# A predicated copy from `ps_x` into `pay` added at the end of the Vector engine's table set-up

A Trainium2 kernel in raw Bass, reviewed for correctness before it was run.

## The reference

~~~python
import numpy as np
import jax
import jax.numpy as jnp
def _softmax(x, axis=-1):
    return jax.nn.softmax(x, axis=axis)
def _gelu(x):
    return jax.nn.gelu(x, approximate=True)
def _silu(x):
    return jax.nn.silu(x)
def _sigmoid(x):
    return jax.nn.sigmoid(x)
def _layernorm(x, axis=-1, eps=1e-05):
    m = jnp.mean(x, axis=axis, keepdims=True)
    v = jnp.var(x, axis=axis, keepdims=True)
    return (x - m) / jnp.sqrt(v + eps)
def _scatter_add(tgt, idx, src, axis=0):
    return tgt.at[idx].add(src)
def _segment_sum(src, seg, n):
    return jax.ops.segment_sum(src, seg, n)
kernel_name = 'mk_gnn_resnorm_d2_gnn_r8_fd6dff'
def setup_inputs(seed: int=0):
    np.random.seed(seed)
    _w = jnp.asarray
    def _rec_inputs():
        import jax
        import jax.numpy as jnp
        _gk = jax.random.key(seed)
        x = -0.0009044 + 1 * jax.random.normal(jax.random.fold_in(_gk, 1), (12500, 16), jnp.float32)
        src = jax.random.randint(jax.random.fold_in(_gk, 2), (400000,), 0, 12500, jnp.int32)
        dst = jax.random.randint(jax.random.fold_in(_gk, 3), (400000,), 0, 12500, jnp.int32)
        _o = jnp.argsort(dst, stable=True)
        src = src[_o]
        dst = dst[_o]
        edge_attr_16 = 0.000189758 + 1.00013 * jax.random.normal(jax.random.fold_in(_gk, 11), (400000, 16), jnp.float32)
        edge_attr_2 = jax.random.uniform(jax.random.fold_in(_gk, 12), (400000, 2), jnp.float32, 0.0, 1)
        return (x, src, dst, edge_attr_16, edge_attr_2)
    x, src, dst, edge_attr_16, edge_attr_2 = _rec_inputs()
    def _L0_gnn_setup():
        import jax, jax.numpy as jnp
        import numpy as np
        N_NODES = 12500
        N_EDGES = 400000
        N_CH = 16
        DT_MIN, DT_MAX = (0.01, 2.0)
        EPS = 1e-06
        key = jax.random.key(seed)
        k1, k2, k3 = jax.random.split(key, 3)
        u = jax.random.normal(k1, (N_NODES, N_CH), dtype=jnp.float32)
        edge_index = jax.random.randint(k2, (2, N_EDGES), 0, N_NODES, dtype=jnp.int64)
        edge_attr = jax.random.uniform(k3, (N_EDGES, 2), dtype=jnp.float32)
        dt = jnp.full((1,), 0.2, dtype=jnp.float32)
        g = jnp.full((1,), 9.81, dtype=jnp.float32)
        return {'u': u, 'edge_index': edge_index, 'edge_attr': edge_attr, 'dt': dt, 'g': g}
    _L0_gnn_all = _L0_gnn_setup()
    _L0_gnn_in = {k: v for k, v in _L0_gnn_all.items() if k in ('dt', 'g')}
    del _L0_gnn_all
    def _L1_gnn_setup():
        import jax, jax.numpy as jnp
        import numpy as np
        N_NODES = 12500
        N_EDGES = 400000
        D_FEAT = 16
        key = jax.random.key(seed)
        k1, k2, k3 = jax.random.split(key, 3)
        x = jax.random.normal(k1, (N_NODES, D_FEAT), dtype=jnp.float32)
        edge_index = jax.random.randint(k2, (2, N_EDGES), 0, N_NODES, dtype=jnp.int64)
        edge_attr = jax.random.normal(k3, (N_EDGES, D_FEAT), dtype=jnp.float32)
        return {'x': x, 'edge_index': edge_index, 'edge_attr': edge_attr}
    _L1_gnn_all = _L1_gnn_setup()
    _L1_gnn_in = {k: v for k, v in _L1_gnn_all.items() if k in ()}
    del _L1_gnn_all
    return {'x': x, 'src': src, 'dst': dst, 'edge_attr_16': edge_attr_16, 'edge_attr_2': edge_attr_2, 'L0_gnn_dt': _L0_gnn_in['dt'], 'L0_gnn_g': _L0_gnn_in['g']}
def reference(x, src, dst, edge_attr_16, edge_attr_2, L0_gnn_dt, L0_gnn_g):
    import jax
    import jax.numpy as jnp
    def _L0_gnn_ref(u, edge_index, edge_attr, dt, g):
        import jax, jax.numpy as jnp
        import numpy as np
        N_NODES = 12500
        N_EDGES = 400000
        N_CH = 16
        DT_MIN, DT_MAX = (0.01, 2.0)
        EPS = 1e-06
        src, dst = (edge_index[0], edge_index[1])
        N = u.shape[0]
        dx = jnp.maximum(edge_attr[:, 0], EPS)
        inv_dx = 1.0 / dx
        slope_e = edge_attr[:, 1] * inv_dx
        diff = (u[dst] - u[src]) * inv_dx[:, None]
        d1 = jax.ops.segment_sum(diff, dst, num_segments=N) - jax.ops.segment_sum(diff, src, num_segments=N)
        slope_edge = jnp.broadcast_to(slope_e[:, None], (slope_e.shape[0], u.shape[1]))
        S = jax.ops.segment_sum(slope_edge, dst, num_segments=N)
        dt_c = jnp.clip(dt, DT_MIN, DT_MAX)
        u_next = u - dt_c * (u * d1 + g * S)
        return u_next
    def _L1_gnn_ref(x, edge_index, edge_attr):
        import jax, jax.numpy as jnp
        import numpy as np
        N_NODES = 12500
        N_EDGES = 400000
        D_FEAT = 16
        nb_node = x.shape[0]
        dst = edge_index[1]
        sums = jax.ops.segment_sum(edge_attr, dst, num_segments=nb_node)
        counts = jax.ops.segment_sum(jnp.ones((edge_attr.shape[0],), dtype=edge_attr.dtype), dst, num_segments=nb_node)
        denom = jnp.where(counts > 0, counts, jnp.ones_like(counts))
        return sums / denom[:, None]
    edge_index = jnp.stack([src, dst])
    x = _layernorm(x + _L0_gnn_ref(x, edge_index, edge_attr_2, L0_gnn_dt, L0_gnn_g), axis=-1)
    x = _layernorm(x + _L1_gnn_ref(x, edge_index, edge_attr_16), axis=-1)
    return x
_drawn_inputs = setup_inputs
def setup_inputs(seed=0):
    import zlib
    import numpy as np
    out = dict(_drawn_inputs(seed))
    spreads = {}
    factors = {}
    for name, (base, spread) in spreads.items():
        noise = np.random.default_rng([zlib.crc32(name.encode()), seed]).standard_normal(out[name].shape)
        drawn = base * np.exp(spread * noise) if base else spread * noise
        out[name] = jnp.asarray(drawn.astype(out[name].dtype))
    for name, factor in factors.items():
        out[name] = (out[name] * factor).astype(out[name].dtype)
    return out
~~~

## The kernel before

This version passed the check below.

Parts that the change does not touch are left out, as marked.

~~~python
import concourse.bass as bass
from concourse import mybir
from contextlib import ExitStack
def gnn_kernel(nc, x, src, dst, edge_attr_16, edge_attr_2, dt_in, g_in, out):
    f32, bf16, f16, i32 = mybir.dt.float32, mybir.dt.bfloat16, mybir.dt.float16, mybir.dt.int32
    ALU = mybir.AluOpType
    ACT = mybir.ActivationFunctionType
    AX = mybir.AxisListType.X
    ds = bass.ds
    P = 128
    NODES, F = x.shape
    EDGES = src.shape[0]
    J = 25
    CH = P * J
    C = EDGES // CH
    assert C * CH == EDGES and C % 2 == 1 and C <= P and C >= 7
    LO = P // F
    HI = -(-NODES // LO)
    HB = -(-HI // 32) * 8
    HCOL = 4 * HB
    LASTB = HI - 3 * HB
    HOT = 3 * HB + -(-LASTB // 4) * 4
    assert 0 < LASTB <= HB and HOT <= HCOL
    WIN = 112
    PWIN = 64
    JA = 13
    PARTS = [(0, JA), (JA, J)]
    SPL = 3
    HLV = 2
    V = 2 * F + 2
    ONE = V - 1
    PADN = NODES + 140
    XR = 125
    XC = NODES // XR
    HT = -(-HI // P)
    FULLH = NODES // LO // P
    SIXTEENS = XR // 16 * 16
    RING, LEAD = 13, 12
    assert XR == C
    assert NODES <= 1 << 14 and WIN == 16 * 7 and PWIN == 1 << 6
    FAR = 1 << 15
    EPS = 1e-5
    xparts_d = nc.dram_tensor("xparts_d", [PADN, SPL * F], bf16, kind="Internal").ap()
    rel_d = nc.dram_tensor("rel_d", [C, CH], f16, kind="Internal").ap()
# ... lines 45 to 49 left out
    with ctx:
        def sb(name, shape, dt):
            return ctx.enter_context(nc.sbuf_tensor(name, shape, dt))
        def pb(name, shape, dt):
            return ctx.enter_context(nc.psum_tensor(name, shape, dt))
        def sem(name):
            return ctx.enter_context(nc.semaphore(name))
# ... lines 57 to 76 left out
        SPREAD = J * HLV * LO * F
# ... lines 78 to 84 left out
        PARTW = SPL * V
# ... lines 86 to 95 left out
        col_h = sb("col_h", [P, HCOL], f16)
        col_i = sb("col_i", [P, P], i32)
        col_f = sb("col_f", [P, P], f32)
        row_i = sb("row_i", [P, 1], i32)
# ... lines 100 to 120 left out
        QS = 8
        stage_tab = sb("stage_tab", [1, (C + 1) * QS], i32)
        gdt = sb("gdt", [P, 4], f32)
        ps_src = pb("ps_src", [P, 4, 512], f32)
        ps_x = pb("ps_x", [P, 3, 512], f32)
        ps_w = pb("ps_w", [P, 512], f32)
        PER = 10
        PAY0 = P // 2
        assert PAY0 + J * (F + 1) <= 512
        pay = ps_w[:, PAY0:PAY0 + J * (F + 1)].rearrange("p (j v) -> p j v", v=F + 1)
        x_dst = pay[:, :, 0:F]
        scaled = ps_x[:, 1, 0:J * F].rearrange("p (j f) -> p j f", f=F)
        left = ps_x[:, 2, 0:J * (F + 1)].rearrange("p (j v) -> p j v", v=F + 1)
        TPB = 512 * 4 // (P * 2)
        turned = ps_x[:, :, :].rearrange("p q n -> p (q n)").bitcast(bf16).rearrange("p (j e) -> p j e", e=P)
        turned_last = ps_w[:, 0:P // 2].bitcast(bf16)
        further_node = fin_mem[:, :].bitcast(bf16)[:, 0:J * P].rearrange("p (j e) -> p j e", e=P)
        x_rows = dst_sum[0:XR, 0:XC * F]
        x_rest = dst_sum[0:XR, XC * F:2 * XC * F].rearrange("p (n f) -> p n f", f=F)
        CLEAR = (2 * XC * F, 2 * XC * F + CH)
# ... lines 141 to 220 left out
        PAIRS = (C - 3) // 2
        def bc(ap, axis, n):
            u = ap.unsqueeze(axis)
            shape = list(u.shape)
# ... lines 225 to 236 left out
        HALF = LO // 2
        turned_src = ps_src[:, :, :].rearrange("p q (h m) -> p (q h) m", m=P)
        def fin_bank(h, half):
            return [ps_x[:, 0, :], ps_x[:, 1, :], ps_x[:, 2, :], ps_w][h % 2 * 2 + half]
        big = fin_mem
        NF = HT * P
# ... lines 243 to 255 left out
        TURN_AT, PART_AT = 3, 7
        TAIL = NODES * F - FULLH * P * P
        TROW, TCOL = TAIL // P, TAIL % P
        SUM_AT, ROWS_AT = 11, 6
        BANK_AT = ROWS_AT + PER // 2
        FIVES = J // 5
        EARLY = 3
        LATE_AT = {2: 1, 3: 1, 8: 2}
        PIECES = {2: ["x_of_dst"], 3: ["x_in", "rel2"], 4: ["dst_hot"], 5: ["diff"], 6: ["attr_left", "dst_hot"], 7: ["pay", "lo"],
                  8: ["dst_hot"], 9: ["scale", "dst_hot"], 10: ["scaled", "attr_parts"], 11: ["left", "dst_hot"], 12: ["parts"], 14: ["dst_rel"],
                  15: ["spread"], 16: ["spread"], 18: ["spread"], 19: ["spread"], 22: ["spread"], 23: ["spread"], 24: ["slope"]}
        FIRST_PIECES = {0: ["dst_rel", "slope"]}
        SECOND_PIECES = {0: ["attr_left", "rel2"] + ["dst_hot"] * 5 + ["attr_parts", "dst_rel", "x_of_dst", "x_in", "lo", "diff", "pay", "scale", "scaled", "left", "parts",
                            "slope"] + ["spread"] * 6}
        FIRST_HALF = ["dst_rel", "slope"]
        A_STEPS, B_STEPS, W_STEPS = 2, 21, 3
        NSTEP = A_STEPS + B_STEPS + W_STEPS
        HOTS_FREE, HOTS_READY = 5, 2
# ... lines 274 to 363 left out
        def _(pool):
            nc.gpsimd.iota(col_i[:, :], pattern=[[1, P]], base=0, channel_multiplier=0).then_inc(gi_done, 1)
            nc.gpsimd.iota(row_i[:, :], pattern=[[0, 1]], base=0, channel_multiplier=1).then_inc(gi_done, 1)
            nc.gpsimd.iota(col_h[:, :], pattern=[[1, HCOL]], base=0, channel_multiplier=0,
# ... lines 368 to 381 left out
            AHEAD, GROUP = 10, 5
# ... lines 383 to 389 left out
            nc.gpsimd.tensor_tensor(attr.rearrange("p h (l f) -> p (h l) f", f=F),
                                    sum_f.rearrange("p h l v -> p (h l) v")[:, :, F + 1:2 * F + 1],
                                    bc(stat[:, 2 * HT * LO:3 * HT * LO], 2, F), ALU.mult).then_inc(attr_ready, 1)
        @block.scalar
        def _(act):
# ... lines 395 to 426 left out
            def finish(n, k, b, first=False):
# ... lines 428 to 430 left out
                if isinstance(n, int) and n == 0:
                    act.wait_ge(lo_ready, 1)
                    nc.scalar.copy(lo_rows[:, :, :, :], bc(lo_hot[:, :, :], 3, F)).then_inc(lo_rows_ready, 1)
                act.wait_ge(pay_ready, n + 1)
                nc.scalar.copy(parts[:, :, 0, 0:F + 1], pay[:, :, :]).then_inc(part0_ready, 1)
                act.wait_ge(scaled_ready, n + 1)
                if not (isinstance(n, int) and n == 0):
# ... lines 438 to 441 left out
                if not (isinstance(n, int) and n == 0):
                    act.wait_ge(lo_ready, n + 1)
                    nc.scalar.copy(lo_rows[:, :, :, :], bc(lo_hot[:, :, :], 3, F)).then_inc(lo_rows_ready, 1)
            def attr_parts(m, k, b, first=False):
                act.wait_ge(a16_loaded[b], k * 32 + 32)
# ... lines 447 to 491 left out
        def _(pe):
# ... lines 493 to 496 left out
            for part in range(2):
                nc.tensor.matmul(ps_x[0:1, 0, part * P:part * P + C], part_lim[0:C, part:part + 1], ident[0:C, 0:C], start=True, stop=True)
            for t in range(3):
                last = nc.tensor.matmul(ps_x[:, 1, t * P:t * P + C], ones[0:C, :], base_diag[0:C, t, 0:C], start=True, stop=True)
            last.then_inc(tab_sum, 1)
            pe.wait_ge(gi_done, 3)
# ... lines 503 to 508 left out
            def take_row(nodes, window, j):
                return nc.tensor.matmul(ps_x[:, j // PER, (j % PER) * SPL * F:(j % PER + 1) * SPL * F],
                                        nodes[0:WIN, j, :], window, start=True, stop=True)
            def take_rows(nodes, window):
# ... lines 513 to 540 left out
                pe.wait_ge(dst_hot_ready, 1)
                pe.wait_ge(parts_ready, 1)
                for j in range(J):
                    last = take_sum(j)
                last.then_inc(win_sum_ready, 1)
                further_sums(further_span(pe, 0, sum_tab))
            def further_sums(span):
                def more(g, first):
                    pe.wait_ge(more_dhot, g + 1)
                    further_sum().then_inc(more_sum, 1)
                further_in(pe, span, more)
            def first_matmul(out_bank, weights, moving, stop):
                return nc.tensor.matmul(out_bank, weights, moving, start=False, stop=stop)
            def matmul_again(out_bank, weights, moving, stop):
                return nc.tensor.add_instruction(mybir.InstMatmult(
                    name=nc.get_next_instruction_name(), engine=pe.engine, start_tensor_calc=False, stop_tensor_calc=stop,
                    tile_size=(P, P), tile_position=(0, 0), ldweights=False,
                    ins=[pe.lower_ap(moving), pe.lower_ap(weights)], outs=[pe.lower_ap(out_bank)]))
            def tile(c, j, stop, does_sums, does_rows):
                if j % HOTS_READY == 0:
                    pe.wait_ge(hi_hot_ready, c * J + j + min(HOTS_READY, J - j))
                for k in range(HLV):
                    weights = spread[:, j, k, :, :].rearrange("p l f -> p (l f)")
                    for q in range(4):
                        wide = HB if q < 3 else LASTB
                        last = (matmul_again if q else first_matmul)(ps_src[:, q, 0:wide], weights, hi_hot[:, slot(j), q * HB:q * HB + wide],
                                                                     stop and k == HLV - 1)
                    if k == HLV - 1:
                        last.then_inc(hi_hot_free, 1)
                    first, count = (0, 1) if k == 0 else (1, 2)
                    for s in range((j - SUM_AT) * 3 + first, (j - SUM_AT) * 3 + first + count):
                        if does_sums and 0 <= s < J:
                            one = take_sum(s)
                            if s == J - 1:
                                one.then_inc(win_sum_ready, 1)
                    r = (j - ROWS_AT) * 2 + k
                    if does_rows and 0 <= r < J:
                        one = take_row(node_of_dst, xwin[0:WIN, :], r)
                        if r == J - 1:
                            one.then_inc(x_dst_ready, 1)
            def turn_sums(h):
                n = min(P, HCOL - h * P)
                if h == 0:
                    pe.wait_ge(win_added, C)
                if h >= 2:
                    pe.wait_ge(fin_free, h - 1)
                for l in range(LO):
                    last = nc.tensor.transpose(fin_bank(h, l // HALF)[0:n, (l % HALF) * SPL * V:(l % HALF + 1) * SPL * V],
                                               dst_sum[0:SPL * V, h * P * LO + l:h * P * LO + l + (n - 1) * LO + 1:LO],
                                               ident[0:SPL * V, 0:SPL * V])
                last.then_inc(fin_dst, 1)
            def stage(c, finish, begin):
                if finish:
                    further_rows(c + 1)
                    span = further_span(pe, c + 1, sum_tab)
                for j in range(J):
                    if j % 5 == 0:
                        pe.wait_ge(spread_ready, c * FIVES + (j // 5 + 1))
                    if j == SUM_AT and finish:
                        pe.wait_ge(dst_hot_ready, c + 2)
                        pe.wait_ge(parts_ready, c + 2)
                        pe.wait_ge(win_added, c + 1)
                    if j == ROWS_AT and begin:
                        pe.wait_ge(win_loaded, c * 16 + 48)
                        pe.wait_ge(node_hot_ready, c + 3)
                        pe.wait_ge(x_dst_added, c + 2)
                    if j == BANK_AT and begin:
                        pe.wait_ge(parts_ready, c + 2)
                    tile(c, j, not finish and j == J - 1, finish, begin)
                    if j == SUM_AT + (J - 1) // 3 and finish:
                        further_sums(span)
                    if not finish and 0 <= j - TURN_AT < HT:
                        turn_sums(j - TURN_AT)
            pe.wait_ge(tables_ready, 1)
            x_of_dst(0)
            further_rows(0)
            pe.wait_ge(x_dst_added, 1)
            pe.wait_ge(parts_ready, 1)
            x_of_dst(1)
            window_sums_first()
            with pe.Fori(0, C - 2) as i:
                stage(i, True, True)
            stage(C - 2, True, False)
            stage(C - 1, False, False)
            nc.tensor.matmul(ps_w[0:1, 0:1], ident[:, 0:1], ident[:, 0:1], start=True, stop=True).then_inc(src_done, 1)
            for h in range(HT):
                n = min(P, HCOL - h * P)
                q = (h * P + n - 1) // HB
                pe.wait_ge(src_in[0], q // 2 + 1)
                if q:
                    pe.wait_ge(src_in[1], (q + 1) // 2)
                nc.tensor.transpose(turned_src[0:n, h if h < H2 else h + 8 - H2, :], src_t[:, h * P:h * P + n], ident[:, :]).then_inc(fin_ps, 1)
        @block.vector
        def _(dve):
            v = nc.vector
            count = [0]
            def step(ins):
                count[0] += 1
                ins.then_inc(dve_step, 1)
            def settle(base=0):
                dve.wait_ge(dve_step, base + count[0])
            v.memset(zeros[:, :], 0.0).then_inc(zeros_ready, 1)
            step(v.memset(ones[:, :], 1.0))
            v.memset(top[:, :], 0.0).then_inc(hi_hot_free, LEAD)
            v.memset(x_fin[:, FULLH, :], 0.0).then_inc(x_fin_clear, 1)
            step(v.memset(lim[:, :], 0.0))
            step(v.memset(stage_tab[:, :], 0))
            v.memset(dx[:, :], 0.0).then_inc(more_x, 1)
            v.memset(w[:, :], 0.0).then_inc(more_a, 1)
            v.memset(more_rel[:, :], 0.0).then_inc(more_b, 1)
            step(v.memset(parts_mem[:, :], 0.0))
            dve.wait_ge(gi_done, 3)
            step(v.tensor_copy(col_f[:, :], col_i[:, :]))
            step(v.tensor_copy(row_f[:, :], row_i[:, :]))
            v.tensor_scalar(row_neg[:, :], row_i[:, :], -1.0, None, ALU.mult).then_inc(row_neg_ready, 1)
            settle()
            step(v.memset(lim[:, 3:4], EPS))
            step(v.memset(parts[:, :, 0, ONE:ONE + 1], 1.0))
            step(v.tensor_scalar(ident[:, :], col_f[:, :], row_f[:, 0:1], None, ALU.is_equal))
            step(v.tensor_scalar(ident_b[:, :], col_f[:, :], row_f[:, 0:1], None, ALU.is_equal))
            step(v.tensor_scalar(before[:, :], col_f[:, :], row_f[:, 0:1], None, ALU.is_gt))
            settle()
            xr = x_rows.rearrange("p (n f) -> p n f", f=F)
            dve.wait_ge(x_loaded, 32)
            dve.wait_ge(xpart0_ready, 1)
            v.tensor_tensor(x_rest, xr, x_split[:, :, 0, :], ALU.subtract).then_inc(xrest_ready, 1)
            dve.wait_ge(dst_all_loaded, 32)
            for part, (lo, hi) in enumerate(PARTS):
                step(v.tensor_reduce(part_lim[0:C, part:part + 1], dst_all[:, lo * P:hi * P], AX, ALU.min))
            settle()
            step(v.tensor_tensor(lim[0:C, 0:1], part_lim[0:C, 0:1], part_lim[0:C, 1:2], ALU.min))
            dve.wait_ge(xrest_ready, 1)
            dve.wait_ge(xpart1_ready, 1)
            v.tensor_tensor(x_split[:, :, 2, :], x_rest, x_split[:, :, 1, :], ALU.subtract).then_inc(xparts_ready, 1)
            settle()
            for part, (lo, hi) in enumerate(PARTS):
                v.tensor_scalar(rel_split[:, lo * P:hi * P].rearrange("c (j p) -> c j p", p=P),
                                dst_all[:, lo * P:hi * P].rearrange("c (p j) -> c j p", p=P),
                                lim[0:C, 0:1], None, ALU.subtract).then_inc(rel_ready, 1)
            for part, (lo, hi) in enumerate(PARTS):
                v.tensor_reduce(part_lim[0:C, 2 + part:3 + part], dst_all[:, lo * P:hi * P], AX, ALU.max).then_inc(dst_max_ready, 1)
            step(v.tensor_scalar(part_off[0:C, :], part_lim[0:C, 0:2], lim[0:C, 0:1], None, ALU.subtract))
            step(v.tensor_scalar(base_diag[0:C, 0, 0:C], ident[0:C, 0:C], lim[0:C, 0:1], None, ALU.mult))
            dve.wait_ge(dst_max_ready, 2)
            step(v.tensor_tensor(lim[0:C, 1:2], part_lim[0:C, 2:3], part_lim[0:C, 3:4], ALU.max))
            step(v.tensor_tensor(part_i[0:C, :], part_lim[0:C, 2:4], part_lim[0:C, 0:2], ALU.subtract))
            settle()
            for part in range(2):
                step(v.tensor_scalar(base_diag[0:C, 1 + part, 0:C], ident[0:C, 0:C], part_off[0:C, part:part + 1], None, ALU.mult))
            step(v.tensor_tensor(more_i[0:C, 0:1], lim[0:C, 1:2], lim[0:C, 0:1], ALU.subtract))
            step(v.tensor_tensor(part_i[0:C, 0:1], part_i[0:C, 0:1], part_i[0:C, 1:2], ALU.max))
            settle()
            step(v.tensor_single_scalar(more_i[0:C, 1:2], more_i[0:C, 0:1], 4, ALU.arith_shift_right))
            step(v.tensor_single_scalar(part_i[0:C, 1:2], part_i[0:C, 0:1], PWIN.bit_length() - 1, ALU.arith_shift_right))
            settle()
            step(v.tensor_single_scalar(more_i[0:C, 0:1], more_i[0:C, 1:2], 9363, ALU.mult))
            step(v.tensor_single_scalar(part_i[0:C, 0:1], part_i[0:C, 1:2], 1, ALU.min))
            settle()
            step(v.tensor_single_scalar(more_i[0:C, 1:2], more_i[0:C, 0:1], 16, ALU.arith_shift_right))
            settle()
            step(v.tensor_single_scalar(more_i[0:C, 2:3], more_i[0:C, 1:2], 1, ALU.add))
            step(v.tensor_copy(more_f[0:C, 0:1], more_i[0:C, 1:2]))
            settle()
            v.tensor_tensor(more_f[0:C, 1:2], more_i[0:C, 2:3], part_i[0:C, 0:1], ALU.mult).then_inc(tab_sum, 1)
            dve.wait_ge(tab_sum, 2)
            by_stage = stage_tab[:, :].rearrange("o (s q) -> o q s", q=QS)
            for part in range(2):
                step(v.tensor_copy(by_stage[:, 5 + part, 1:C + 1], ps_x[0:1, 0, part * P:part * P + C]))
            step(v.tensor_copy(base_tab[0:1, 0:C], ps_w[0:1, 0:C]))
            step(v.tensor_copy(more_tab[0:1, 0:C + 1], ps_w[0:1, P:P + C + 1]))
            step(v.tensor_copy(sum_tab[0:1, 0:C + 1], ps_w[0:1, 2 * P:2 * P + C + 1]))
            settle()
            v.tensor_copy(bases_all[:, :, 0:C], ps_x[:, 1, 0:3 * P].rearrange("p (t c) -> p t c", c=P)[:, :, 0:C]).then_inc(tables_ready, 1)
            dve.wait_ge(tables_ready, 1)
            step(v.tensor_copy(by_stage[:, 0, 1:C + 1], sum_tab[0:1, 0:C]))
            step(v.tensor_copy(by_stage[:, 1, 0:C + 1], sum_tab[0:1, 0:C + 1]))
            step(v.tensor_copy(by_stage[:, 2, 0:C + 1], more_tab[0:1, 0:C + 1]))
            step(v.tensor_copy(by_stage[:, 3, 0:C], more_tab[0:1, 1:C + 1]))
            step(v.tensor_copy(by_stage[:, 4, 1:C + 1], base_tab[0:1, 0:C]))
            settle()
            start = count[0]
            def x_dst_add(out_t):
                for q in range(3):
                    n = min(PER, J - q * PER)
                    yield v.tensor_reduce(out_t[:, q * PER:q * PER + n, :],
                                          ps_x[:, q, 0:n * SPL * F].rearrange("p (j k f) -> p j f k", k=SPL, f=F), AX, ALU.add)
            done = {}
            COUNTS = (1 << 14) - 1
            assert C * (NODES // WIN + 1) <= COUNTS
            def load_stage(s):
                sums_first, sums_last, rows_first, rows_last, base, base_a, base_b = nc.values_load_multi_w_load_instructions(
                    stage_tab[0:1, ds(s * QS, QS - 1)], engines=[dve.engine])[1]
                done["window"] = (sums_first & COUNTS, sums_last & COUNTS)
                done["span"] = (rows_first & COUNTS, rows_last & COUNTS)
                done["base"] = base
                done["part_bases"] = (base_a, base_b)
            def finish(n, k, b, piece, base_step):
                def settle_here(mark=None):
                    dve.wait_ge(dve_step, base_step + (count[0] if mark is None else done[mark]))
                if piece == "x_of_dst":
                    if isinstance(n, int) and n == 0:
                        load_stage(n)
                    span = done["span"]
                    dve.wait_ge(x_dst_ready, n + 1)
                    dve.wait_ge(dst_rel_ready, n + 1)
                    if not (isinstance(n, int) and n == 0):
                        dve.wait_ge(win_added, n)
                    for ins in x_dst_add(x_dst):
                        step(ins)
                    if "window_rel" in done:
                        settle_here("window_rel")
                    step(v.tensor_scalar(more_rel[:, :], dst_rel[:, b, :], 0.0, None, ALU.add))
                    done["x"] = count[0]
                    def more(g, first):
                        settle_here()
                        dve.wait_ge(more_a, g * 5 + 1)
                        v.tensor_scalar(more_rel[:, :], more_rel[:, :], float(-WIN), None, ALU.add).then_inc(more_a, 1)
                        dve.wait_ge(more_a, g * 5 + 2)
                        v.tensor_tensor(more_node[:, :, :], bc(more_rel[:, :], 2, WIN), bc(col_f[:, 0:WIN], 1, J), ALU.is_equal).then_inc(more_hot, 1)
                        dve.wait_ge(more_x, g + 2)
                        for ins in x_dst_add(x_dst_more):
                            ins.then_inc(more_a, 1)
                        dve.wait_ge(more_a, g * 5 + 5)
                        v.tensor_tensor(x_dst[:, :, :], x_dst[:, :, :], x_dst_more[:, :, :], ALU.add).then_inc(more_a, 1)
                    further_in(dve, span, more)
                if piece == "attr_parts":
                    dve.wait_ge(attr_left_ready, n + 1)
                    dve.wait_ge(attr1_ready, n + 1)
                    v.tensor_tensor(parts[:, :, 2, F + 1:2 * F + 1], attr_rest[:, :, :], parts[:, :, 1, F + 1:2 * F + 1], ALU.subtract)
                if piece == "lo":
                    if isinstance(n, int) and n == 0:
                        dve.wait_ge(src_loaded[0], 32)
                    step(v.tensor_single_scalar(lo_i[:, :], src_i[:, b, :], LO - 1, ALU.bitwise_and))
                    step(v.tensor_single_scalar(hi_i[:, :], src_i[:, b, :], LO.bit_length() - 1, ALU.logical_shift_right))
                    settle_here()
                    step(v.tensor_copy(hi_f[:, b, :], hi_i[:, :]))
                    v.tensor_tensor(lo_hot[:, :, :], bc(lo_i[:, :], 2, LO), bc(col_i[:, 0:LO], 1, J), ALU.is_equal).then_inc(lo_ready, 1)
                if piece == "x_in":
                    settle_here("x")
                    dve.wait_ge(more_a, done["span"][1] * 5 + 1)
                    dve.sem_inc(x_dst_added, 1)
                if piece == "diff":
                    dve.wait_ge(slope_ready, n + 1)
                    step(v.tensor_copy(pay[:, :, F], slope[:, :]))
                    dve.wait_ge(gathered[b], (k + 1) * 16 * J)
                    xs = x_src[:, b, :].rearrange("p (j f) -> p j f", f=F)
                    step(v.tensor_tensor(x_dst[:, :, :], x_dst[:, :, :], xs, ALU.subtract))
                if piece == "pay":
                    settle_here()
                    v.tensor_tensor(pay[:, :, 0:F], x_dst, bc(w[:, :], 2, F), ALU.mult).then_inc(pay_ready, 1)
                if piece == "scale":
                    dve.wait_ge(part0_ready, n + 1)
                    step(v.tensor_reduce(top[:, :], pay[:, :, 0:F], AX, ALU.max, apply_absolute_value=True))
                    settle_here()
                    step(v.tensor_single_scalar(top[:, :].bitcast(i32), top[:, :].bitcast(i32), 0x7F800000, ALU.bitwise_and))
                    settle_here()
                    step(v.tensor_scalar(top[:, :].bitcast(i32), top[:, :].bitcast(i32), float(15 << 23), None, ALU.max))
                    settle_here()
                    step(v.tensor_scalar(unscale[:, :].bitcast(i32), top[:, :].bitcast(i32), -1.0, float(268 << 23), ALU.mult, ALU.add))
                    done["unscale"] = count[0]
                    step(v.tensor_scalar(scale[:, b, :].bitcast(i32), top[:, :].bitcast(i32), float(-(14 << 23)), None, ALU.add))
                if piece == "scaled":
                    settle_here("unscale")
                    v.tensor_tensor(scaled, pay[:, :, 0:F], bc(unscale[:, :], 2, F), ALU.mult).then_inc(scaled_ready, 1)
                if piece == "left":
                    dve.wait_ge(part0_ready, n + 1)
                    v.tensor_tensor(left, pay, parts[:, :, 0, 0:F + 1], ALU.subtract).then_inc(left_ready, 1)
                if piece == "parts":
                    dve.wait_ge(scaled_ready, n + 1)
                    dve.wait_ge(half0_ready, n + 1)
                    step(v.tensor_tensor(halves[:, :, 1, :], scaled, halves[:, :, 0, :], ALU.subtract))
                    done["half1"] = count[0]
                    settle_here()
                    dve.wait_ge(left_ready, n + 1)
                    dve.wait_ge(part1_ready, n + 1)
                    v.tensor_tensor(parts[:, :, 2, 0:F + 1], left, parts[:, :, 1, 0:F + 1], ALU.subtract).then_inc(parts_ready, 1)
                if piece == "rel2":
                    dve.wait_ge(dst_rel_ready, n + 1)
                    for part, (lo, hi) in enumerate(PARTS):
                        step(v.tensor_scalar(dst_rel2[:, lo:hi, :], bc(dst_rel[:, b, lo:hi], 2, 2), bases_all[:, 1 + part, ds(n, 1)], None, ALU.subtract))
                    done["rel2"] = count[0]
                if piece == "dst_hot":
                    at = done.setdefault(piece, 0)
                    done[piece] += 1
                    five = slice(at * 5, at * 5 + 5)
                    if at == 0:
                        settle_here("rel2")
                        if not (isinstance(n, int) and n == 0):
                            dve.wait_ge(win_sum_ready, n)
                    ins = v.tensor_tensor(dst_of_node[:, five, :].rearrange("p j (n t) -> p j n t", t=2),
                                          bc(col_h[:, 0:PWIN].rearrange("p (n t) -> p n t", t=2), 1, 5),
                                          bc(dst_rel2[:, five, :], 2, PWIN // 2), ALU.is_equal)
                    if at == FIVES - 1:
                        ins.then_inc(dst_hot_ready, 1)
                    else:
                        step(ins)
                if piece == "spread":
                    at = done.setdefault(piece, 0)
                    done[piece] += 1
                    if at == 0:
                        settle_here("half1")
                        dve.wait_ge(lo_rows_ready, n + 1)
                    spread_half(n, at // 2, at % 2)
                if piece == "attr_left":
                    attr_left(n, b)
            def attr_left(m, b):
                dve.wait_ge(attr0_ready, m + 1)
                v.tensor_tensor(attr_rest[:, :, :], a16[:, b, :].rearrange("p (j f) -> p j f", f=F),
                                parts[:, :, 0, F + 1:2 * F + 1], ALU.subtract).then_inc(attr_left_ready, 1)
            def add_window(n, b, base_step):
                span = done["window"]
                base = nc.s_assert_within(done["base"], 0, NODES - 1,
                                          skip_runtime_bounds_check_because="it is the least dst of a chunk")
                dve.wait_ge(win_sum_ready, n + 1)
                if not (isinstance(n, int) and n == 0):
                    dve.wait_ge(win_added, n)
                win_a, win_b = [dst_sum[0:PARTW, ds(nc.s_assert_within(part_base, 0, NODES - 1,
                                                                       skip_runtime_bounds_check_because="it is the least dst of a part"), PWIN)]
                                for part_base in done["part_bases"]]
                step(v.tensor_tensor(win_a, win_a, ps_w[0:PARTW, 0:PWIN], ALU.add))
                step(v.tensor_scalar(far[:, :], dst_rel2[:, :, 0], float(PWIN), float(FAR), ALU.is_lt, ALU.mult))
                dve.wait_ge(dve_step, base_step + count[0])
                v.tensor_tensor(win_b, win_b, ps_w[0:PARTW, PWIN:2 * PWIN], ALU.add).then_inc(win_added, 1)
                step(v.tensor_tensor(more_rel[:, :], dst_rel[:, b, :], far[:, :], ALU.add))
                def more(g, first):
                    dve.wait_ge(dve_step, base_step + count[0])
                    dve.wait_ge(win_added, n + 1)
                    dve.wait_ge(more_b, g * 2 + 1)
                    v.tensor_tensor(more_node[:, :, :], bc(more_rel[:, :], 2, WIN), bc(col_f[:, 0:WIN], 1, J), ALU.is_equal).then_inc(more_dhot, 1)
                    dve.wait_ge(more_dhot, g + 1)
                    v.tensor_scalar(more_rel[:, :], more_rel[:, :], float(-WIN), None, ALU.add).then_inc(more_b, 1)
                    dve.wait_ge(more_sum, g + 1)
                    wn = dst_sum[0:PARTW, ds(later(base, g, first, 0), WIN)]
                    v.tensor_tensor(wn, wn, ps_w[0:PARTW, 0:WIN], ALU.add).then_inc(more_b, 1)
                further_in(dve, span, more)
                dve.wait_ge(more_b, span[1] * 2 + 1)
                dve.sem_inc(window_done, 1)
            def spread_half(n, five, q):
                if q == 0 and isinstance(n, int) and n == 0:
                    dve.wait_ge(xparts_stored, 64)
                elif q == 0:
                    dve.wait_ge(hi_hot_free, n * J + (five * 5 + 5 + LEAD - J))
                tiles = slice(five * 5, five * 5 + 5)
                ins = v.tensor_tensor(spread[:, tiles, q, :, :], lo_rows[:, tiles, :, :], bc(halves[:, tiles, q, :], 2, LO), ALU.mult)
                if q == HLV - 1:
                    ins.then_inc(spread_ready, 1)
            def begin(m, k, b, piece, base_step):
                if piece == "dst_rel":
                    dve.wait_ge(dst_loaded[b], k * 32 + 32)
                    v.tensor_scalar(dst_rel[:, b, :], dst_i[:, b, :], base_all[:, ds(m, 1)], None, ALU.subtract).then_inc(dst_rel_ready, 1)
                if piece == "slope":
                    dve.wait_ge(a2_loaded[b], k * 32 + 32)
                    step(v.tensor_scalar(dx[:, :], a2[:, b, 0:2 * J:2], 1e-6, None, ALU.max))
                    dve.wait_ge(dve_step, base_step + count[0])
                    step(v.reciprocal(w[:, :], dx[:, :]))
                    dve.wait_ge(dve_step, base_step + count[0])
                    v.tensor_tensor(slope[:, :], a2[:, b, 1:2 * J:2], w[:, :], ALU.mult).then_inc(slope_ready, 1)
            def one_hot(c, b, j):
                if j % HOTS_FREE == 0:
                    dve.wait_ge(hi_hot_free, c * J + j + min(HOTS_FREE, J - j))
                v.tensor_scalar(hi_hot[:, slot(j), 0:HOT], col_h[:, 0:HOT], hi_f[:, b, j:j + 1], scale[:, b, j:j + 1],
# ... lines 902 to 970 left out
            G = HT * LO
# ... lines 972 to 985 left out
            op(v.tensor_scalar(mean, sums[:, :, F], gdt[:, 1:2], None, ALU.mult))
            op(v.tensor_tensor(k3, k3, bc(mean, 2, F), ALU.add))
            op(v.scalar_tensor_tensor(k3, k3, gdt[:, 3:4], x3, ALU.mult, ALU.add))
            dve.wait_ge(src_done, 1)
# ... lines 990 to 998 left out
            for n in range(2):
# ... lines 1000 to 1003 left out
                for i in range(2):
                    op(v.tensor_reduce(stats(3, i), blocks(u_all, i), AX, ALU.add))
                    op(v.tensor_scalar(stats(3, i), stats(3, i), 1.0 / F, None, ALU.mult))
                    v.tensor_tensor(blocks(u_all, i), blocks(u_all, i), bc(stats(3, i), 2, F), ALU.subtract).then_inc(centred, 1)
                for i in range(2):
                    dve.wait_ge(squared, n * 2 + i + 1)
                    v.tensor_reduce(stats(0, i), blocks(tmp_all, i), AX, ALU.add).then_inc(var_ready, 1)
                for i in range(2):
                    dve.wait_ge(std_ready, n * 2 + i + 1)
                    op(v.reciprocal(stats(4, i), stats(1, i)))
                    ins = v.tensor_tensor(blocks(u_all, i), blocks(u_all, i), bc(stats(4, i), 2, F), ALU.mult)
                    op(ins) if n == 0 else ins.then_inc(out_ready, 1)
_INS = ['x', 'src', 'dst', 'edge_attr_16', 'edge_attr_2', 'L0_gnn_dt', 'L0_gnn_g']
def kernel(**inputs):
# ... lines 1018 to 1023 left out
    for name in _INS:
        a = _np.ascontiguousarray(inputs[name])
        arrays[f"in_{name}_dram"] = a
        args.append(nc.dram_tensor(f"in_{name}_dram", a.shape, _mybir.dt.from_np(a.dtype), kind="ExternalInput").ap())
    out = nc.dram_tensor("out_0_dram", inputs['x'].shape, _mybir.dt.float32, kind="ExternalOutput").ap()
# ... lines 1029 to 1032 left out
~~~

## The change

After the per-stage scalar table is filled and settled, the Vector engine runs one `copy_predicated` over the first two edge slots of the payload view in PSUM. The 0/1 integers of `col_i` act as the mask and the broadcast base row in `ps_x` bank 1 is the data, so slot 1 takes the row and slot 0 keeps its contents. The payload is rewritten by `x_dst_add` before anything uses it, so the results of the kernel should stay the same. The instruction is counted with `step` and settled before `start = count[0]`, so later step bases shift with it.

~~~diff
--- before.py
+++ after.py
@@ -717,8 +717,10 @@
             step(v.tensor_copy(by_stage[:, 2, 0:C + 1], more_tab[0:1, 0:C + 1]))
             step(v.tensor_copy(by_stage[:, 3, 0:C], more_tab[0:1, 1:C + 1]))
             step(v.tensor_copy(by_stage[:, 4, 1:C + 1], base_tab[0:1, 0:C]))
             settle()
+            step(v.copy_predicated(pay[:, 0:2, 0:F], bc(col_i[:, 0:2], 2, F), bc(ps_x[:, 1, 0:F], 1, 2)))
+            settle()
             start = count[0]
             def x_dst_add(out_t):
                 for q in range(3):
                     n = min(PER, J - q * PER)
~~~

## The check

The check is the build for the chip, then a run in the instruction-level simulator with its race detector on. The run must end, and the outputs must be finite and agree with the reference within bounds. The ways it can end:

A. it passes
B. a data race: two accesses to the same memory (SBUF, PSUM or DRAM) that nothing orders, a PSUM bank conflict among them
C. a semaphore race: a wait that different increments can meet, or an increment or clear that is not ordered with a wait and can change what the wait sees
D. deadlock or hang: instructions wait on each other for ever, whether the build finds the cycle, the simulator stops, or the run times out
E. NaN or inf turns up in an output or on the way
F. wrong values: finite, but they differ from the reference by more than the check allows
G. a read of memory that was never written or still holds another tile's data, or an access out of bounds
H. the build refuses the kernel: no space, an operand or instruction that the hardware rules do not allow, or a check of the builder such as low-precision accumulation
I. the chip stops the program with an error

## The review, before the run

**Operands and shapes.** `pay[:, 0:2, 0:F]` is [128, 2, 16] fp32 in `ps_w`, columns 64–79 and 81–96. The mask `bc(col_i[:, 0:2], 2, F)` is int32 in SBUF with values 0 and 1. The data `bc(ps_x[:, 1, 0:F], 1, 2)` is fp32 with a zero-step middle dimension. All three have the same shape and start at partition 0. Only one tensor input lies in PSUM, which is the limit for VectorE in the Trainium skill's "PSUM" page, and a 4-byte write there is legal. The build could still dislike the mask dtype or the instruction form, a smaller risk.

**Initialisation.** `col_i` comes from an iota behind `gi_done`. `ps_x[:, 1, 0:F]` was written on all 128 partitions by the `ones`/`base_diag` matmul with t = 0. Slot 0 of `pay` is not written. If the simulator counts the destination of a predicated copy as a read, that is an unwritten read on most partitions, since the visible table reads touch only row 0 of `ps_w`.

**Values.** `x_dst_add(x_dst)` overwrites `pay[:, :, 0:F]` for all 25 slots before `diff`, `pay` or `scale` reads it. The written values are dead, and no numeric change follows.

**Semaphore counts.** `step` raises `count[0]` and `dve_step` together, and `start` is taken afterwards. The second `settle()` covers the copy, so later same-engine writes to `pay` are ordered. No other semaphore changes, so no deadlock appears.

**Write side, `ps_w`.** The reads of `ps_w[0:1, ...]` into `base_tab`, `more_tab` and `sum_tab` are settled earlier. PE next uses `ps_w` for the window sums, behind `parts_ready`, or in the further-rows path, whose rounds appear to need a one-hot (`more_hot`) that the Vector engine makes later. The write looks safe.

**Read side, `ps_x` bank 1: the place that deserves the least trust.** Before the change, the last Vector read of these tables was `v.tensor_copy(bases_all[:, :, 0:C], ps_x[:, 1, 0:3 * P]...).then_inc(tables_ready, 1)`. That increment tells PE the banks are free. PE then runs `pe.wait_ge(tables_ready, 1)` followed by `x_of_dst(0)`.

`take_row` writes `ps_x[:, j // PER, (j % PER) * SPL * F:...]` with PER = 10 and SPL*F = 48. So j = 10 writes bank 1, columns 0–47, on all 128 edge partitions. The new instruction reads bank 1, columns 0–15, on the same partitions.

The new read comes after `tables_ready`, then five `by_stage` copies and a `settle()`. `dve_step` is the Vector engine's own counter, and no PE wait on it is visible.

An ordering would need another edge from a later Vector instruction into `x_of_dst(0)`. The analogous waits in `stage` are `win_loaded`, `node_hot_ready` and, for later chunks, `x_dst_added` and `parts_ready`. The window load needs the bases, available at `tables_ready`. The node one-hot appears to come from `rel_split`/`rel_d` and `row_neg`, all produced earlier. `x_dst_added` and `parts_ready` cannot gate chunk 0, because the Vector engine waits for `x_dst_ready` before raising them.

The DMA latency probably makes PE late in practice, but that is timing, not order. The "PSUM" page also says that a PE write and a Vector access in one bank and quadrant collide, so even disjoint columns would not help. The remaining doubt is an unseen wait, for example ACT building `node_of_dst` for chunk 0 only after a Vector `attr_left_ready`.

**Chances.** A 17%, B 61%, C 1%, D 1%, E 1%, F 1%, G 6%, H 11%, I 1%.

Forecast: B

## The result

The version failed with a data race.

~~~text
PsumBankConflict: PSUM bank conflict (core 0): PE WRITE(ps_x) and the earlier DVE READ(ps_x) both use PSUM bank 5, partitions 0-31, and nothing orders them: the earlier instruction is DVE instruction #55 and engine PE is only synchronized with DVE instructions through #49. Two engines may not access one 2048-byte PSUM bank within the same 32-partition quadrant at the same time, reads included and whether or not their bytes overlap (here partitions 0-127 on DVE and 0-127 on PE): the bank is one single-ported RAM per partition and the hardware does not arbitrate. On trn2 the NEFF runs to completion and NRT reports TRAINIUM_NC_ERROR_TYPE_PSUM_COLLISION (NRT_EXEC_COMPLETED_WITH_ERR, code 1004), a colliding read can return corrupted data and a colliding Activation or DVE write is mostly dropped; measured for every pairing of a PE write, an Activation read or write and a DVE read or write in one block, clean across quadrants and across banks. Order the two with a semaphore wait, or put them on different banks. (neuron-cc's scheduler fences such pairs, in a pass concourse does not run; Tile serializes the accesses to each PSUM bank.)
Prior Instruction I-3039 : DVE CopyPredicated wait:S[dve_step]>=39 out=[dt.float32@ps_w_set+64:[[512, 128], [17, 2], [1, 16]]] in=[dt.int32@col_i_set:[[128, 128], [1, 2], [0, 16]], dt.float32@ps_x_set+512:[[1536, 128], [0, 2], [1, 16]]]  update:S[dve_step]++1
Current Instruction I-1495 :  PE Matmult out=[dt.float32@ps_x_set+512:[[1536, 128], [1, 48]]] in=[dt.bfloat16@xwin_set:[[48, 112], [1, 48]], dt.bfloat16@nodes_mem_set+1280:[[3328, 112], [1, 128]]] start_tensor_calc=True stop_tensor_calc=True tile_size=(128, 128) tile_position=(0, 0) 
~~~

## The repair

A later version passed the same check. Against the failing version:

~~~diff
--- before.py
+++ after.py
@@ -704,27 +704,27 @@
             v.tensor_tensor(more_f[0:C, 1:2], more_i[0:C, 2:3], part_i[0:C, 0:1], ALU.mult).then_inc(tab_sum, 1)
             dve.wait_ge(tab_sum, 2)
             by_stage = stage_tab[:, :].rearrange("o (s q) -> o q s", q=QS)
             for part in range(2):
                 step(v.tensor_copy(by_stage[:, 5 + part, 1:C + 1], ps_x[0:1, 0, part * P:part * P + C]))
             step(v.tensor_copy(base_tab[0:1, 0:C], ps_w[0:1, 0:C]))
             step(v.tensor_copy(more_tab[0:1, 0:C + 1], ps_w[0:1, P:P + C + 1]))
             step(v.tensor_copy(sum_tab[0:1, 0:C + 1], ps_w[0:1, 2 * P:2 * P + C + 1]))
             settle()
+            step(v.copy_predicated(pay[:, 0:2, 0:F], bc(col_i[:, 0:2], 2, F), bc(ps_x[:, 1, 0:F], 1, 2)))
+            settle()
             v.tensor_copy(bases_all[:, :, 0:C], ps_x[:, 1, 0:3 * P].rearrange("p (t c) -> p t c", c=P)[:, :, 0:C]).then_inc(tables_ready, 1)
             dve.wait_ge(tables_ready, 1)
             step(v.tensor_copy(by_stage[:, 0, 1:C + 1], sum_tab[0:1, 0:C]))
             step(v.tensor_copy(by_stage[:, 1, 0:C + 1], sum_tab[0:1, 0:C + 1]))
             step(v.tensor_copy(by_stage[:, 2, 0:C + 1], more_tab[0:1, 0:C + 1]))
             step(v.tensor_copy(by_stage[:, 3, 0:C], more_tab[0:1, 1:C + 1]))
             step(v.tensor_copy(by_stage[:, 4, 1:C + 1], base_tab[0:1, 0:C]))
-            settle()
-            step(v.copy_predicated(pay[:, 0:2, 0:F], bc(col_i[:, 0:2], 2, F), bc(ps_x[:, 1, 0:F], 1, 2)))
             settle()
             start = count[0]
             def x_dst_add(out_t):
                 for q in range(3):
                     n = min(PER, J - q * PER)
                     yield v.tensor_reduce(out_t[:, q * PER:q * PER + n, :],
                                           ps_x[:, q, 0:n * SPL * F].rearrange("p (j k f) -> p j f k", k=SPL, f=F), AX, ALU.add)
             done = {}
             COUNTS = (1 << 14) - 1
~~~

## Which parts matter

Each of these was run through the same check:

- only the part of the repair at lines 713 to 713 (from `v.tensor_copy(bases_all[:, :, 0:C], ps_x[:, 1, 0:3 * P].rearrange("p (`) of the failing version: failed with a data race, as before
- only the part of the repair at lines 720 to 721 (from `settle()`) of the failing version: passed the check

## Why

The fault is the position of one read of PSUM. The added line `step(v.copy_predicated(pay[:, 0:2, 0:F], bc(col_i[:, 0:2], 2, F), bc(ps_x[:, 1, 0:F], 1, 2)))` reads bank 1 of `ps_x`. The Vector engine had already given that bank away when it ran `v.tensor_copy(bases_all[:, :, 0:C], ...).then_inc(tables_ready, 1)`.

PE runs `pe.wait_ge(tables_ready, 1)` and then `x_of_dst(0)`. `take_row` writes `ps_x[:, j // PER, (j % PER) * SPL * F:...]`. With `PER = 10` and `SPL * F = 48`, slot j = 10 lands in bank 1 at column 0. This is the Matmult in the message: output `ps_x_set+512`, 48 columns wide, weights at `nodes_mem_set+1280`, which is 10 * 128. Bank 5 in the message is also this bank, because `ps_src` takes four banks ahead of `ps_x`.

The engine numbers agree. Counting the Vector instructions of the block from the first `memset`, the `bases_all` copy is the 49th. The five `by_stage` copies after it are 50 to 54, and the predicated copy is the 55th. The message says the read is "DVE instruction #55" and that PE is "only synchronized with DVE instructions through #49". The steps agree too: 39 come before the copy, matching its `wait:S[dve_step]>=39`.

So PE's latest ordering edge from the Vector engine at that point is `tables_ready`, raised six instructions before the read. The settles on either side of the copy are waits by the Vector engine on its own counter, and they hold nothing on PE. Program order rules out `x_of_dst(1)` as the writer: PE waits for `x_dst_added` first, and in the lines shown the Vector engine raises that only in `x_in`, well after instruction 55.

The repair moves the copy and a `settle()` ahead of the `bases_all` copy. The Vector engine then waits until the predicated copy has finished before it starts the instruction that raises `tables_ready`, so PE's existing wait covers the read. That is a cure, not a silencing: no check is relaxed, and the read is really ordered before PE's next write to the bank, in `x_of_dst(0)`.

The runs of parts decide which lines count. Deleting the late `settle()` and copy alone passed, so the late copy was the cause. Inserting the early copy while keeping the late one failed with a data race as before. The insertion removes nothing by itself; it keeps the instruction in the kernel at an ordered place, as the pass of the whole repair shows. The deleted `settle()` has nothing to do with the fault, since another one still stands before `start = count[0]`.

Three things are not settled. It is not shown whether the early copy needs the `settle()` that follows it; a version without it was not run. It is not shown whether the copy's write to `ps_w` was ordered at the late position, because the run stopped at `ps_x`. The message of the failing partial run is not printed.

## On a chip

Possibly: the "PSUM" page of the Trainium skill reports that a matmul write and a VectorE read in one bank and quadrant at the same time raise `PSUM_COLLISION`, end the run with status 1004 and can corrupt the read. The copied values look dead, because `x_dst_add(x_dst)` overwrites `pay`, so the likely harm is the error status rather than a wrong output. Whether the two would really meet depends on when PE reaches slot 10 of `x_of_dst(0)`, and nothing shown times that.

## The review in hindsight

The forecast was right, and it named the exact pair. The deciding step was to read `tables_ready` as the hand-over of `ps_x` to PE: "The new read comes after `tables_ready`, then five `by_stage` copies and a `settle()`. `dve_step` is the Vector engine's own counter, and no PE wait on it is visible." It had also computed that j = 10 writes bank 1, columns 0–47, which is the Matmult in the message.

It also tried other possible edges (`win_loaded`, the one-hots, `x_dst_added`, `parts_ready`) and kept 17% for a wait in the lines left out. That was a fair allowance, and the run shows that no such wait orders this pair.

Two side doubts were answered by the repair. The mask dtype and the possible unwritten read of slot 0 of `pay` raised nothing at the earlier position, where the same instruction passed. The statement that the `ps_w` write "looks safe" was not tested at the late position, since the run stopped earlier.

## What to carry to other kernels

When an instruction is added after a line that raises a semaphore, list what that semaphore hands to another engine, and check that the new instruction touches none of it. A wait by an engine on its own counter, with no later signal to the engine that received the hand-over, orders nothing for that engine. In PSUM, do the check per bank and quadrant, reads included and even for disjoint columns; and place a late read before the signal, with its completion covered by it.
